# A change to a kernel

A Trainium2 kernel in raw Bass. Each change is traced through the code before it is run; then its result is given, and at the end why.

## The inputs

From the reference program:

~~~python
kernel_name = 'mk_rec_standalone_d1_rec_r8_e3acd2'
_drawn_inputs = setup_inputs
def setup_inputs(seed: int=0):
    np.random.seed(seed)
    _w = jnp.asarray
    def _rec_inputs():
        import jax
        import jax.numpy as jnp
        _rk = jax.random.key(seed)
        r_x0 = -0.000292821 + 1.00034 * jax.random.normal(jax.random.fold_in(_rk, 1), (512, 32, 64), jnp.float32)
        return r_x0
    r_x0 = _rec_inputs()
    def _L0_rec_setup():
        import jax, jax.numpy as jnp
        import numpy as np
        BATCH, FIELD, EMB = (256, 32, 64)
        LAYER_SIZES = [64, 64, 64]
        OUT_DIM = 1
        FINAL_DIM = sum(LAYER_SIZES)
        def _cin_layer(W, b, xk, x0):
            return jnp.einsum('ohm,bhd,bmd->bod', W, xk, x0) + b[None, :, None]
        key = jax.random.key(seed)
        ks = jax.random.split(key, 10)
        inp = {'x0': jax.random.normal(ks[0], (BATCH, FIELD, EMB), dtype=jnp.float32), 'W1': jax.random.normal(ks[1], (LAYER_SIZES[0], FIELD, FIELD), dtype=jnp.float32) * 0.05, 'b1': jax.random.normal(ks[2], (LAYER_SIZES[0],), dtype=jnp.float32) * 0.05, 'W2': jax.random.normal(ks[3], (LAYER_SIZES[1], LAYER_SIZES[0], FIELD), dtype=jnp.float32) * 0.05, 'b2': jax.random.normal(ks[4], (LAYER_SIZES[1],), dtype=jnp.float32) * 0.05, 'W3': jax.random.normal(ks[5], (LAYER_SIZES[2], LAYER_SIZES[1], FIELD), dtype=jnp.float32) * 0.05, 'b3': jax.random.normal(ks[6], (LAYER_SIZES[2],), dtype=jnp.float32) * 0.05, 'W_out': jax.random.normal(ks[7], (FINAL_DIM, OUT_DIM), dtype=jnp.float32) * 0.05, 'b_out': jax.random.normal(ks[8], (OUT_DIM,), dtype=jnp.float32) * 0.05}
        return inp
    _L0_rec_all = _L0_rec_setup()
    _L0_rec_in = {k: v for k, v in _L0_rec_all.items() if k in ('W1', 'b1', 'W2', 'b2', 'W3', 'b3', 'W_out', 'b_out')}
    del _L0_rec_all
    return {'r_x0': r_x0, 'L0_rec_W1': _L0_rec_in['W1'], 'L0_rec_b1': _L0_rec_in['b1'], 'L0_rec_W2': _L0_rec_in['W2'], 'L0_rec_b2': _L0_rec_in['b2'], 'L0_rec_W3': _L0_rec_in['W3'], 'L0_rec_b3': _L0_rec_in['b3'], 'L0_rec_W_out': _L0_rec_in['W_out'], 'L0_rec_b_out': _L0_rec_in['b_out']}
def setup_inputs(seed=0):
    import zlib
    import numpy as np
    out = dict(_drawn_inputs(seed))
    spreads = {}
    factors = {'L0_rec_b2': 6.441}
    for name, (base, spread) in spreads.items():
        noise = np.random.default_rng([zlib.crc32(name.encode()), seed]).standard_normal(out[name].shape)
        drawn = base * np.exp(spread * noise) if base else spread * noise
        out[name] = jnp.asarray(drawn.astype(out[name].dtype))
    for name, factor in factors.items():
        out[name] = (out[name] * factor).astype(out[name].dtype)
    return out
~~~

## The kernel

This version passes the check below. Parts that the changes do not touch are left out, as marked.

~~~python
from contextlib import ExitStack
import numpy as np
import concourse.bass as bass
from concourse import mybir
F32 = mybir.dt.float32
F32R = mybir.dt.float32r
ALU = mybir.AluOpType
ACT = mybir.ActivationFunctionType
AX_X = mybir.AxisListType.X
P = 128
FIELDS = 32
UNITS = 64
QUADS = P // FIELDS
BASE = 8
CC, DD, AC, AD = range(4)
TILES = 4
BANK = 512
KINDS = 4
MIX, MIX_HALF, EXCESS_C, EXCESS_D = range(4)
# ... lines 20 to 22 left out
def constants():
    row, col = np.arange(P)[:, None], np.arange(P)[None, :]
    is_x, is_square = row < 2 * FIELDS, col >= 2 * FIELDS
    def sums(index, fields, t):
# ... lines 27 to 29 left out
    first = np.where(row < 2 * FIELDS, sums(col, row, CC), sums(col, row, DD))
    rolls = np.concatenate([is_x & sums(col, row, t) for t in (CC, DD)] + [first], 1)
# ... lines 32 to 34 left out
    turns = np.concatenate([mix, *excess], 1)
# ... lines 36 to 39 left out
def build(nc, x, W1, b1, W2, b2, W3, b3, W_out, b_out, turns_in, rolls_in, picks_in, y):
    BATCH, _, EMB = x.shape
    BJ = 16
    COLS = BJ * EMB
    HALVES = COLS // BANK
    GRANULES = BATCH // (QUADS * BJ)
    CHUNKS = GRANULES * QUADS
    MM = FIELDS * FIELDS
    HALF = FIELDS // 2
    WIDE = FIELDS + HALF
    with ExitStack() as ctx:
        def sb(name, shape, dt=F32):
            return ctx.enter_context(nc.sbuf_tensor(name, shape, dt))
        def sem(name):
            return ctx.enter_context(nc.semaphore(name))
        acc = ctx.enter_context(nc.psum_tensor("acc", [P, 4, BANK], F32))
        sums = ctx.enter_context(nc.psum_tensor("sums", [P, 2, HALVES, BANK], F32))
        sb("unused", [P, 480])
        x_all = sb("x_all", [P, GRANULES * COLS])
        x_rep = sb("x_rep", [P, QUADS, COLS])
        parts = sb("parts", [P, 2, KINDS, COLS])
        stack = sb("stack", [P, QUADS, COLS], F32R)
        z = sb("z", [P, 2, 2, COLS])
        z_hi = sb("z_hi", [P, 2, TILES, COLS], F32R)
        z_lo = sb("z_lo", [P, 2, TILES, COLS], F32R)
        uv = sb("uv", [P, 2, COLS])
        w_hi = sb("w_hi", [P, TILES, P], F32R)
        w_lo = sb("w_lo", [P, TILES, P], F32R)
        rolls = sb("rolls", [P, 2, P], F32R)
        low_hi = sb("low_hi", [P, P], F32R)
        low_lo = sb("low_lo", [P, P], F32R)
        uv_sum = sb("uv_sum", [P, QUADS, GRANULES * BJ])
        x_sum = sb("x_sum", [P, GRANULES * BJ])
        turns = sb("turns", [P, 4, P])
        rolls_f = sb("rolls_f", [P, 3 * P])
        picks = sb("picks", [P, QUADS + 1, QUADS])
        cols = sb("cols", [P, 8])
        w3_col = sb("w3_col", [P, 1])
        v_w2 = sb("v_w2", [P, WIDE + 1])
# ... lines 79 to 88 left out
        ROW = 2 * FIELDS
        setup = x_all[:, 3 * COLS:]
        wg = setup[:, 0:WIDE * ROW]
        w3_sb = setup[:, 3 * MM:4 * MM]
        w2_sb = setup[:, 4 * MM:5 * MM]
        w1_sb = z[0:UNITS, 1, 0, 0:MM].rearrange("p (r c) -> p r c", c=FIELDS)
        rows = wg.rearrange("p (r c) -> p r c", c=ROW)
        def pair_weights(base, distances, transposed):
            step = ROW if transposed else 1
            first = base * (ROW + 1) + distances.start * step
            return bass.AP(wg.tensor, wg.offset + first, [list(wg.ap[0]), [step, len(distances)], [ROW + 1, FIELDS]])
        w3_in = [sem(f"w3_in{half}") for half in range(2)]
        w2_in, w1_in = [sem(f"w2_in{half}") for half in range(2)], sem("w1_in")
        w3_col_in, w2_col_in, cols_late_in, rolls_in_sb = sem("w3_col_in"), sem("w2_col_in"), sem("cols_late_in"), sem("rolls_in_sb")
        low_zero, table_in, rolls_ready = sem("low_zero"), sem("table_in"), sem("rolls_ready")
        v_done, v_copied, v_copied_low, v_whole = sem("v_done"), sem("v_copied"), sem("v_copied_low"), sem("v_whole")
        g_done, g_copied, g_copied_low, long_g = sem("g_done"), sem("g_copied"), sem("g_copied_low"), sem("long_g")
        wide_h, sym_done, low_done = sem("wide_h"), sem("sym_done"), sem("low_done")
        mix_in, excess_in, half_ready = sem("mix_in"), sem("excess_in"), sem("half_ready")
        first_rolls_in, rolls_zero, idle_zero = sem("first_rolls_in"), sem("rolls_zero"), sem("idle_zero")
        linear_done, linear_done_low = sem("linear_done"), sem("linear_done_low")
        first_turned, rest_turned, sq_copied = sem("first_turned"), sem("rest_turned"), sem("sq_copied")
        low_turned, first_hi, rest_hi = sem("low_turned"), sem("first_hi"), sem("rest_hi")
        first_ready, rest_ready = sem("first_ready"), sem("rest_ready")
        low_hi_done, low_ready = sem("low_hi_done"), sem("low_ready")
        x0_in, x_in = sem("x0_in"), sem("x_in")
        x0_hi_done, x_hi_done, x_lo_done = sem("x0_hi_done"), sem("x_hi_done"), sem("x_lo_done")
        sq_done, sq_hi_done, sq_lo_done = sem("sq_done"), sem("sq_hi_done"), sem("sq_lo_done")
        stack_in = [sem(f"stack_in{g}") for g in range(QUADS)]
        rep_in = [sem(f"rep_in{g}") for g in range(QUADS)]
        c_rolled, d_rolled = sem("c_rolled"), sem("d_rolled")
        ac_done, ad_done = sem("ac_done"), sem("ad_done")
        cc_hi, cc_full, cc_lo = sem("cc_hi"), sem("cc_full"), sem("cc_lo")
        dd_hi, dd_full, dd_lo = sem("dd_hi"), sem("dd_full"), sem("dd_lo")
        ac_hi, ac_lo, ad_hi, ad_lo = sem("ac_hi"), sem("ac_lo"), sem("ad_hi"), sem("ad_lo")
        HI = {CC: cc_hi, DD: dd_hi, AC: ac_hi, AD: ad_hi}
        LO = {CC: cc_lo, DD: dd_lo, AC: ac_lo, AD: ad_lo}
        used = [sem(f"{name}_used") for name in ("cc", "dd", "ac", "ad")]
        stack_used, half_done = sem("stack_used"), sem("half_done")
        uv_ready, summed, x_summed = sem("uv_ready"), sem("summed"), sem("x_summed")
        beta_ready, tail_ready, y_done, y_ready, y_out = (
            sem("beta_ready"), sem("tail_ready"), sem("y_done"), sem("y_ready"), sem("y_out"))
        def over_granules(engine, body):
            body(0, 0, True)
            with engine.Fori(0, (GRANULES - 4) // 2) as pair:
# ... lines 134 to 139 left out
        G_BANKS, G_FIELDS, SPAN = 4, FIELDS // 4, BANK * 4 // FIELDS
        g_psum = acc.rearrange("p a (b c) -> p a b c", c=SPAN)
        WIDTH = FIELDS
        v_psum = acc.rearrange("p (k a) (b c) -> p k (a b) c", k=2, c=WIDTH)
        low_bank = (1, 0, 3, 2)
        up, down = slice(0, UNITS), slice(UNITS, P)
        def x_cols(G):
            return x_all[:, bass.ds(G * COLS, COLS)]
        def flat(t):
# ... lines 149 to 154 stand in the diff
            def load_x(G, landed):
                sp.dma_start(x_cols(G).rearrange("p (j d) -> p j d", d=EMB),
                             x_dram[bass.ds(G, 1)].rearrange("o p j d -> (o p) j d")).then_inc(landed, 16)
            def rep(G, g):
# ... lines 159 to 167 stand in the diff
                            sp.wait_ge((x_lo_done, sq_hi_done, sq_lo_done)[k - 1], G + 1)
# ... lines 169 to 184 stand in the diff
            rep(0, 1)
# ... lines 186 to 196 stand in the diff
                    return
                def next_rep(g):
                    sp.wait_ge(ad_done, QUADS * G + g + 1)
                    sp.nop(nofuse=True)
                    rep(G + 1, g)
# ... lines 202 to 208 stand in the diff
                    load_x(G + 2, x_in)
                for g in range(QUADS):
                    next_rep(g)
                    next_stack(g)
            over_granules(sp, granule)
            sp.wait_ge(y_ready, 1)
            sp.dma_start(y.rearrange("(p g) o -> p (g o)", g=QUADS), y_sb[:]).then_inc(y_out, 16)
# ... lines 216 to 221 stand in the diff
            pool.dma_start(cols[:, 4:5], W_out[UNITS:3 * UNITS, :]).then_inc(cols_late_in, 16)
            pool.dma_start(cols[:, 5:6], b_out.rearrange("(p o) -> p o", o=1).to_broadcast((P, 1))).then_inc(cols_late_in, 16)
            pool.dma_start(cols[0:UNITS, 0:1], b1.rearrange("(p o) -> p o", o=1)).then_inc(cols_late_in, 16)
            pool.dma_start(cols[UNITS:P, 0:1], W_out[0:UNITS, :]).then_inc(cols_late_in, 16)
            def x_low(G, slot):
                pool.wait_ge(x_hi_done, G)
                nc.gpsimd.tensor_tensor(parts[:, slot, 1, :].bitcast(F32R), x_cols(G), parts[:, slot, 0, :],
                                        ALU.subtract).then_inc(x_lo_done, 1)
            def sq_low(G, slot):
# ... lines 231 to 240 stand in the diff
                pool.wait_ge(HI[t], n + 1)
                nc.gpsimd.tensor_tensor(z_lo[:, s, t, :], z[:, s, t - AC, :], z_hi[:, s, t, :].bitcast(F32),
                                        ALU.subtract).then_inc(LO[t], 1)
            def widen(rows_to, rows_from, cols_to, cols_from):
                nc.gpsimd.tensor_copy(rows[0:UNITS, rows_to, cols_to], w1_sb[:, rows_from, cols_from]).then_inc(wide_h, 1)
            pool.wait_ge(w1_in, 16)
            own, more = slice(0, FIELDS), slice(FIELDS, WIDE)
# ... lines 248 to 269 stand in the diff
                    n, s = QUADS * G + g + 1, (g + 1) % 2
# ... lines 271 to 290 stand in the diff
                nc.scalar.activation(parts[:, slot, 0, :].bitcast(F32R), x_cols(G), ACT.Copy).then_inc(x_hi_done, 1)
            def square_high(G, slot):
                nc.scalar.activation(parts[:, slot, 2, :].bitcast(F32R), x_cols(G), ACT.Square).then_inc(sq_hi_done, 1)
            def square_full(G, slot):
                nc.scalar.activation(parts[:, slot, 3, :], x_cols(G), ACT.Square).then_inc(sq_done, 1)
            def squared(n, s, t, first):
                read, rounded, whole = (ac_done, cc_hi, cc_full) if t == CC else (ad_done, dd_hi, dd_full)
                act.wait_ge(read, n + 1)
                if not first:
                    act.wait_ge(used[t], n - 1)
                bank = flat(sums[:, t, :, :])
                nc.scalar.activation(z_hi[:, s, t, :], bank, ACT.Square).then_inc(rounded, 1)
                nc.scalar.activation(bank, bank, ACT.Square).then_inc(whole, 1)
            def ac_high(n, s, first):
                act.wait_ge(ac_done, n + 1)
                if not first:
                    act.wait_ge(used[AC], n - 1)
                nc.scalar.activation(z_hi[:, s, AC, :], z[:, s, 0, :], ACT.Copy).then_inc(ac_hi, 1)
            def uv_out(c, s, first):
                act.wait_ge(used[AD], c + 1)
# ... lines 311 to 315 left out
            nc.scalar.activation(low[0:UNITS, 2:4, :], low[0:UNITS, 0:2, :], ACT.Square).then_inc(table_in, 1)
            act.wait_ge(v_done, 1)
            for at in (FIELDS, UNITS + FIELDS):
                some = slice(at, at + FIELDS)
                nc.scalar.activation(v_w2[some, 0:FIELDS], v_psum[FIELDS:UNITS, 1, :, 0], ACT.Copy).then_inc(v_copied_low, 1)
                nc.scalar.activation(v_w2[some, FIELDS:WIDE], v_psum[FIELDS:UNITS, 1, 0:HALF, 0], ACT.Copy).then_inc(v_copied_low, 1)
            act.wait_ge(v_copied, 4)
            act.wait_ge(v_copied_low, 4)
            nc.scalar.activation(v_rep[:], v_w2[up, 0:FIELDS].unsqueeze(1).to_broadcast((UNITS, QUADS, FIELDS)), ACT.Copy
                                 ).then_inc(v_whole, 1)
            act.wait_ge(d_rolled, 1)
            nc.scalar.activation(z_hi[:, 0, DD, :], flat(sums[:, DD, :, :]), ACT.Square).then_inc(dd_hi, 1)
            def q_weights(bank):
                some = slice(UNITS, UNITS + FIELDS)
                act.wait_ge(g_done, bank + 1)
                nc.scalar.activation(rows[some, G_FIELDS * bank:G_FIELDS * (bank + 1), 0:WIDE],
                                     g_psum[some, bank, :, 0:WIDE], ACT.Copy).then_inc(g_copied, 1)
                nc.scalar.activation(low[some, 0:2, G_FIELDS * bank:G_FIELDS * (bank + 1)],
                                     g_psum[some, bank, :, WIDE].unsqueeze(1).to_broadcast((FIELDS, 2, G_FIELDS)),
                                     ACT.Copy).then_inc(linear_done, 1)
            q_weights(0)
            q_weights(1)
            act.wait_ge(mix_in, 16)
# ... lines 339 to 359 stand in the diff
            act.wait_ge(wide_h, 4)
            act.wait_ge(g_copied, G_BANKS)
# ... lines 362 to 369 stand in the diff
            act.wait_ge(beta_ready, 1)
            def granule(G, slot, ahead):
                first, last = isinstance(G, int) and G == 0, isinstance(G, int) and G == GRANULES - 1
                for g in range(QUADS):
                    c = QUADS * G + g
                    n, s = c + 1, (g + 1) % 2
                    early = first and g == 0
                    more = not (last and g == QUADS - 1)
# ... lines 378 to 392 stand in the diff
                        x_high(G + 2, slot)
                        square_high(G + 2, slot)
            over_granules(act, granule)
            for h in range(HALVES):
                act.wait_ge(half_done, h + 1)
                if h == 0:
                    act.wait_ge(summed, CHUNKS - 2)
                nc.scalar.activation(uv[:, 1, h * BANK:(h + 1) * BANK], acc[:, 2 + h, :],
                                     ACT.Square, bias=beta[:, 1:2]).then_inc(uv_ready, 1)
        @block.vector
        def _(dve):
            def sum_x(G, g):
                if isinstance(G, int) and G == 0:
                    dve.wait_ge(x0_in, 16)
                else:
                    dve.wait_ge(x_in, 16 * G)
                some = BJ // QUADS
                nc.vector.tensor_reduce(x_sum[:, bass.ds(G * BJ + some * g, some)],
                                        x_all[:, bass.ds(G * COLS + some * EMB * g, some * EMB)].rearrange("p (j d) -> p j d", d=EMB),
                                        AX_X, ALU.add).then_inc(x_summed, 1)
            def product(n, N, ng, s, t, first):
                dve.wait_ge(c_rolled if t == AC else d_rolled, n + 1)
                if t == AC:
                    dve.wait_ge(rep_in[ng], 16 * QUADS * (N + 1))
                if not first:
                    dve.wait_ge(LO[t], n - 1)
                nc.vector.tensor_tensor(z[:, s, t - AC, :], flat(sums[:, t - AC, :, :]), x_rep[:, ng, :],
                                        ALU.mult).then_inc(ac_done if t == AC else ad_done, 1)
            def square_low(n, s, t):
                dve.wait_ge(cc_full if t == CC else dd_full, n + 1)
                nc.vector.tensor_tensor(z_lo[:, s, t, :], flat(sums[:, t, :, :]), z_hi[:, s, t, :].bitcast(F32),
                                        ALU.subtract).then_inc(LO[t], 1)
# ... lines 425 to 432 left out
            for at in (0, UNITS):
                some = slice(at, at + FIELDS)
# ... lines 435 to 437 left out
            some = slice(UNITS + FIELDS, P)
            for step in range(G_BANKS):
                bank = low_bank[step]
                dve.wait_ge(g_done, step + 1)
                nc.vector.tensor_copy(rows[some, G_FIELDS * bank:G_FIELDS * (bank + 1), 0:WIDE],
                                      g_psum[some, bank, :, 0:WIDE]).then_inc(g_copied_low, 1)
                nc.vector.tensor_copy(low[some, 0:2, G_FIELDS * bank:G_FIELDS * (bank + 1)],
                                      g_psum[some, bank, :, WIDE].unsqueeze(1).to_broadcast((FIELDS, 2, G_FIELDS))
                                      ).then_inc(linear_done_low, 1)
            def both_orders(to, base, distances):
                nc.vector.tensor_tensor(to, pair_weights(base, distances, False), pair_weights(base, distances, True),
                                        ALU.add).then_inc(sym_done, 1)
            dve.wait_ge(wide_h, 4)
            dve.wait_ge(g_copied, G_BANKS)
            dve.wait_ge(g_copied_low, G_BANKS)
            dve.wait_ge(long_g, 1)
            both_orders(sym[:, 0:8, :], BASE, range(1, 9))
            both_orders(sym[:, 8:15, :], 0, range(9, 16))
            nc.vector.tensor_copy(sym[:, 15:16, :], pair_weights(0, range(16, 17), False)).then_inc(sym_done, 1)
            dve.wait_ge(sym_done, 3)
            nc.vector.tensor_reduce(eight[:], sym[:, 8:16, :].rearrange("p s i -> p i s"), AX_X, ALU.add).then_inc(sym_done, 1)
            dve.wait_ge(first_hi, 1)
            nc.vector.tensor_tensor(w_lo[:, CC, :], acc[:, 3, 0:P], w_hi[:, CC, :].bitcast(F32), ALU.subtract).then_inc(first_ready, 1)
            dve.wait_ge(sym_done, 4)
# ... lines 462 to 478 stand in the diff
                    c, s = QUADS * G + g, g % 2
                    n, ns = c + 1, (g + 1) % 2
# ... lines 481 to 500 stand in the diff
                        dve.wait_ge(cols_late_in, 7 * 16)
                        dve.wait_ge(beta_ready, 1)
                        nc.vector.tensor_scalar(beta_pick[:], picks[:, QUADS, :], beta[:, 0:1], None, ALU.mult).then_inc(tail_ready, 1)
                        nc.vector.tensor_copy(b23[:], cols[:, 3:4].to_broadcast((P, P))).then_inc(tail_ready, 1)
                        nc.vector.tensor_scalar(w23[:], cols[:, 4:5].to_broadcast((P, QUADS)), float(EMB), None, ALU.mult
                                                ).then_inc(tail_ready, 1)
                    sum_x(G, g)
            over_granules(dve, granule)
            for h in range(HALVES):
                dve.wait_ge(uv_ready, CHUNKS + h)
                at = (GRANULES - 1) * BJ + h * BJ // HALVES
                nc.vector.tensor_reduce(uv_sum[:, QUADS - 1, at:at + BJ // HALVES],
                                        uv[:, 1, h * BANK:(h + 1) * BANK].rearrange("p (j d) -> p j d", d=EMB),
                                        AX_X, ALU.add).then_inc(summed, 1)
            dve.wait_ge(y_done, 1)
            nc.vector.tensor_scalar(y_sb[:], sums[:, 1, 0, 0:QUADS], cols[:, 5:6], None, ALU.add).then_inc(y_ready, 1)
        @block.tensor
        def _(pe):
            def roll(n, G, g, t, first):
                pe.wait_ge(stack_in[g], 16 * KINDS * (G + 1))
                if not first:
                    pe.wait_ge(LO[t], n)
                for h in range(HALVES):
                    mm = nc.tensor.matmul(sums[:, t, h, :], rolls[:, t, :],
                                          stack[:, g, h * BANK:(h + 1) * BANK], start=True, stop=True)
                mm.then_inc(c_rolled if t == CC else d_rolled, 1)
            w3_v = w3_sb.rearrange("p (h m) -> p m h", m=FIELDS)
            w2_v = w2_sb.rearrange("p (h m) -> p m h", m=FIELDS)
            pe.wait_ge(w3_col_in, 32)
            for half in range(2):
                pe.wait_ge(w3_in[half], 16)
            for m in range(FIELDS):
                nc.tensor.matmul(v_psum[0:FIELDS, 0, m, :], w3_v[up, m, :], w3_col[up, :].to_broadcast((UNITS, WIDTH)),
                                 start=True, stop=True)
# ... lines 535 to 546 stand in the diff
            pe.wait_ge(rep_in[0], 16 * QUADS)
            first_rolls(0)
            pe.wait_ge(w2_col_in, 32)
            pe.wait_ge(v_copied, 4)
            pe.wait_ge(v_copied_low, 4)
            for half in range(2):
                pe.wait_ge(w2_in[half], 16)
            for step in range(G_BANKS):
                for at in range(G_FIELDS):
                    nc.tensor.matmul(g_psum[UNITS:UNITS + FIELDS, step, at, 0:WIDE + 1], w2_v[up, G_FIELDS * step + at, :], v_w2[up, :],
                                     start=True, stop=True)
                    bank = low_bank[step]
                    mm = nc.tensor.matmul(g_psum[UNITS + FIELDS:P, bank, at, 0:WIDE + 1], w2_v[down, G_FIELDS * bank + at, :],
                                          v_w2[down, :], start=True, stop=True)
                mm.then_inc(g_done, 1)
            def stay_busy(times):
                for _ in range(times):
                    nc.tensor.matmul(acc[:, 0, :], idle[:, 0:P], idle[:], start=True, stop=True)
            pe.wait_ge(idle_zero, 1)
            pe.wait_ge(g_copied, 1)
            pe.wait_ge(linear_done, 1)
            pe.wait_ge(g_copied_low, 2)
            pe.wait_ge(linear_done_low, 2)
            stay_busy(4)
            pe.wait_ge(half_ready, 1)
            def turn(to, t):
                return nc.tensor.matmul(to, sym[:, QUADS * t:QUADS * (t + 1), :].rearrange("p k i -> p (k i)"),
                                        turns[:, MIX_HALF if t in (CC, DD) else MIX, :], start=True, stop=True)
            pe.wait_ge(linear_done, G_BANKS)
            pe.wait_ge(g_copied, G_BANKS)
            pe.wait_ge(linear_done_low, G_BANKS)
            pe.wait_ge(g_copied_low, G_BANKS)
            pe.wait_ge(sym_done, 1)
            turn(acc[:, 3, 0:P], CC).then_inc(first_turned, 1)
            pe.wait_ge(v_whole, 1)
# ... lines 582 to 588 stand in the diff
                    mm = turn(acc[:, 2, t * P:(t + 1) * P], t)
                mm.then_inc(rest_turned, 1)
            def turn_late():
                pe.wait_ge(excess_in, 16)
                pe.wait_ge(sq_copied, 2)
                pe.wait_ge(low_done, 1)
                nc.tensor.matmul(acc[:, 3, 2 * P:3 * P], low[:].rearrange("p k m -> p (k m)"), turns[:, MIX, :], start=True, stop=False)
                nc.tensor.matmul(acc[:, 3, 2 * P:3 * P], turns[:, EXCESS_C, :], w_sq[:, CC, :], start=False, stop=False)
                nc.tensor.matmul(acc[:, 3, 2 * P:3 * P], turns[:, EXCESS_D, :], w_sq[:, DD, :], start=False, stop=True).then_inc(low_turned, 1)
            def granule(G, slot, ahead):
                first, last = isinstance(G, int) and G == 0, isinstance(G, int) and G == GRANULES - 1
                for g in range(QUADS):
                    c, s = QUADS * G + g, g % 2
                    N, ng = following(G, g)
                    early = first and g == 0
# ... lines 604 to 614 stand in the diff
                        nc.tensor.matmul(out(h), w_hi[:, t, :], cut, start=start, stop=False)
                        nc.tensor.matmul(out(h), w_lo[:, t, :], cut, start=False, stop=False)
                    def rest(t, h):
                        return nc.tensor.matmul(out(h), w_hi[:, t, :], z_lo[:, s, t, h * BANK:(h + 1) * BANK],
                                                start=False, stop=t == AD)
                    def all_rounded(t, start=False):
                        pe.wait_ge(HI[t], c + 1)
                        for h in range(HALVES):
                            rounded(t, h, start)
                    def all_rest(t):
                        pe.wait_ge(LO[t], c + 1)
                        for h in range(HALVES):
                            mm = rest(t, h)
                        mm.then_inc(used[t], 1)
                    def tile(t):
# ... lines 630 to 642 stand in the diff
                        pe.wait_ge(cc_lo, 1)
                        pe.wait_ge(dd_lo, 1)
# ... lines 645 to 653 stand in the diff
                    if late:
# ... lines 655 to 666 stand in the diff
                        pe.wait_ge(stack_in[1], 16 * KINDS)
# ... lines 668 to 680 stand in the diff
                        pe.wait_ge(HI[AD], c + 1)
                        pe.wait_ge(LO[AD], c + 1)
                        for h in range(HALVES):
                            rounded(AD, h, False)
                            rest(AD, h).then_inc(half_done, 1)
                    else:
                        tile(AD)
            over_granules(pe, granule)
            pe.wait_ge(tail_ready, 3)
            pe.wait_ge(x_summed, CHUNKS)
            out = sums[:, 1, 0, 0:QUADS]
# ... lines 692 to 711 left out
~~~

## The check

Each version is built for the chip and then run in the instruction-level simulator with its race detector on. The run must end, and the outputs must be finite and agree with the reference within bounds. A version can fail by a data race, a semaphore race, a deadlock, NaN or inf, wrong values, a read of memory that it has not written, or a refusal by the build. The simulator fills memory that was never written with NaN and refuses most reads of bytes that still belong to an earlier tile.

## Change 1, to the kernel above

~~~diff
--- before.py
+++ after.py
@@ -149,6 +149,10 @@
             return t.rearrange("p a b -> p (a b)")
         idle = z_lo[:, 1, AD, 0:BANK]
         x_dram = x.rearrange("(G j g) m d -> G (g m) j d", j=BJ, g=QUADS)
+        w3_dram, w2_dram = W3.rearrange("o h m -> o (h m)"), W2.rearrange("o h m -> o (h m)")
+        def first_rep(queue, k):
+            queue.dma_start(x_rep[FIELDS * k:FIELDS * (k + 1), 0, :].rearrange("p (j d) -> p j d", d=EMB),
+                            x_dram[0][0:FIELDS]).then_inc(rep_in[0], 16)
         block = ctx.enter_context(nc.Block())
         @block.sync
         def _(sp):
@@ -159,9 +163,9 @@
                 for k in range(QUADS):
                     sp.dma_start(x_rep[FIELDS * k:FIELDS * (k + 1), g, :],
                                  x_all[FIELDS * g:FIELDS * (g + 1), bass.ds(G * COLS, COLS)]).then_inc(rep_in[g], 16)
-            def stack_kinds(G, g, slot):
+            def stack_kinds(G, g, slot, begins):
                 for k in range(KINDS):
-                    if g == 0:
+                    if begins:
                         if k == 0:
                             sp.wait_ge(*((x0_hi_done, 1) if isinstance(G, int) and G == 0 else (x_hi_done, G)))
                         else:
@@ -169,16 +173,12 @@
                         sp.nop(nofuse=True)
                     sp.dma_start(stack[FIELDS * k:FIELDS * (k + 1), g, :].bitcast(F32),
                                  parts[FIELDS * g:FIELDS * (g + 1), slot, k, :]).then_inc(stack_in[g], 16)
-            w3_dram, w2_dram = W3.rearrange("o h m -> o (h m)"), W2.rearrange("o h m -> o (h m)")
-            for half, some in enumerate((up, down)):
-                sp.dma_start(w3_sb[some, :], w3_dram[:, half * MM:(half + 1) * MM]).then_inc(w3_in[half], 16)
-            for some in (up, down):
-                sp.dma_start(v_w2[some, WIDE:WIDE + 1], W_out[UNITS:2 * UNITS, :]).then_inc(w2_col_in, 16)
-            for half, some in enumerate((up, down)):
-                sp.dma_start(w2_sb[some, :], w2_dram[:, half * MM:(half + 1) * MM]).then_inc(w2_in[half], 16)
-            sp.dma_start(rolls_f[:, 2 * P:], rolls_in[:, 2 * P:]).then_inc(first_rolls_in, 16)
+            sp.dma_start(w3_col[up, :], W_out[2 * UNITS:3 * UNITS, :]).then_inc(w3_col_in, 16)
+            sp.dma_start(w3_sb[up, :], w3_dram[:, 0:MM]).then_inc(w3_in[0], 16)
+            for k in range(QUADS // 2):
+                first_rep(sp, k)
+            sp.dma_start(w2_sb[up, :], w2_dram[:, 0:MM]).then_inc(w2_in[0], 16)
             sp.dma_start(w1_sb.rearrange("p r c -> p (r c)"), W1.rearrange("o h m -> o (h m)")).then_inc(w1_in, 16)
-            sp.dma_start(turns[:, MIX, :], turns_in[:, 0:P]).then_inc(mix_in, 16)
             sp.dma_start(rolls_f[up, 0:2 * P], rolls_in[up, 0:2 * P]).then_inc(rolls_in_sb, 16)
             sp.wait_ge(x0_in, 16)
             sp.nop(nofuse=True)
@@ -186,11 +186,10 @@
             load_x(1, x_in)
             sp.dma_start(turns[:, EXCESS_C:, :].rearrange("p t c -> p (t c)"), turns_in[:, P:]).then_inc(excess_in, 16)
             rep(0, 2)
-            stack_kinds(0, 0, 0)
-            stack_kinds(0, 2, 0)
             rep(0, 3)
-            stack_kinds(0, 1, 0)
-            stack_kinds(0, 3, 0)
+            stack_kinds(0, 2, 0, True)
+            for g in (0, 1, 3):
+                stack_kinds(0, g, 0, False)
             def granule(G, slot, ahead):
                 first, last = isinstance(G, int) and G == 0, isinstance(G, int) and G == GRANULES - 1
                 if last:
@@ -202,7 +201,7 @@
                 def next_stack(g):
                     sp.wait_ge(stack_used, QUADS * G + g + 1)
                     sp.nop(nofuse=True)
-                    stack_kinds(G + 1, g, 1 - slot)
+                    stack_kinds(G + 1, g, 1 - slot, g == 0)
                 sp.wait_ge(x_in, 16 * (G + 1))
                 sp.nop(nofuse=True)
                 if ahead:
@@ -216,6 +215,8 @@
             sp.wait_ge(y_out, 16)
         @block.gpsimd
         def _(pool):
+            for some in (up, down):
+                pool.dma_start(v_w2[some, WIDE:WIDE + 1], W_out[UNITS:2 * UNITS, :]).then_inc(w2_col_in, 16)
             pool.dma_start(picks[:].rearrange("p a b -> p (a b)"), picks_in).then_inc(cols_late_in, 16)
             pool.dma_start(cols[0:UNITS, 3:4], b2.rearrange("(p o) -> p o", o=1)).then_inc(cols_late_in, 16)
             pool.dma_start(cols[UNITS:P, 3:4], b3.rearrange("(p o) -> p o", o=1)).then_inc(cols_late_in, 16)
@@ -231,10 +232,9 @@
                 pool.wait_ge(sq_done, G + 1)
                 nc.gpsimd.tensor_tensor(parts[:, slot, 3, :].bitcast(F32R), parts[:, slot, 3, :], parts[:, slot, 2, :],
                                         ALU.subtract).then_inc(sq_lo_done, 1)
-            def ad_high(n, s, first):
+            def ad_high(n, s):
                 pool.wait_ge(ad_done, n + 1)
-                if not first:
-                    pool.wait_ge(used[AD], n - 1)
+                pool.wait_ge(used[AD], n - 1)
                 pool.nop(nofuse=True)
                 nc.gpsimd.tensor_copy(z_hi[:, s, AD, :], z[:, s, 1, :]).then_inc(ad_hi, 1)
             def low_of(n, s, t):
@@ -248,22 +248,18 @@
             for rows_to, rows_from in ((own, own), (more, slice(0, HALF))):
                 widen(rows_to, rows_from, own, own)
                 widen(rows_to, rows_from, more, slice(0, HALF))
+            pool.wait_ge(g_copied, 2)
+            pool.wait_ge(g_copied_low, 2)
+            nc.gpsimd.tensor_copy(rows[down, FIELDS:WIDE, 0:WIDE], rows[down, 0:HALF, 0:WIDE]).then_inc(long_g, 1)
+            pool.wait_ge(sym_done, 6)
+            low_of(0, 0, AC)
             pool.wait_ge(x0_in, 16)
             nc.gpsimd.tensor_copy(parts[:, 0, 0, :].bitcast(F32R), x_cols(0)).then_inc(x0_hi_done, 1)
             pool.wait_ge(x0_hi_done, 1)
             nc.gpsimd.tensor_tensor(parts[:, 0, 1, :].bitcast(F32R), x_cols(0), parts[:, 0, 0, :],
                                     ALU.subtract).then_inc(x_lo_done, 1)
-            pool.wait_ge(x_lo_done, 1)
-            pool.wait_ge(g_copied, 2)
-            pool.wait_ge(g_copied_low, 2)
-            nc.gpsimd.tensor_copy(rows[down, FIELDS:WIDE, 0:WIDE], rows[down, 0:HALF, 0:WIDE]).then_inc(long_g, 1)
-            pool.wait_ge(ac_done, 1)
-            pool.wait_ge(long_g, 1)
-            nc.gpsimd.tensor_copy(z_hi[:, 0, AC, :], z[:, 0, 0, :]).then_inc(ac_hi, 1)
-            pool.wait_ge(sym_done, 6)
-            low_of(0, 0, AC)
+            low_of(0, 0, AD)
             sq_low(0, 0)
-            low_of(0, 0, AD)
             def granule(G, slot, ahead):
                 first, last = isinstance(G, int) and G == 0, isinstance(G, int) and G == GRANULES - 1
                 for g in range(QUADS):
@@ -271,20 +267,23 @@
                     if last and g == QUADS - 1:
                         continue
                     low_of(n, s, AC)
-                    ad_high(n, s, first and g == 0)
+                    if not (first and g < 2):
+                        ad_high(n, s)
                     low_of(n, s, AD)
-                    if first and g == 1:
-                        sq_low(1, 1)
+                    if first and g < 2:
+                        (x_low, sq_low)[g](1, 1)
                     if g >= 2 and ahead:
                         (x_low, sq_low)[g - 2](G + 2, slot)
             over_granules(pool, granule)
         @block.scalar
         def _(act):
-            for some in (up, down):
-                act.dma_start(w3_col[some, :], W_out[2 * UNITS:3 * UNITS, :]).then_inc(w3_col_in, 16)
-            for k in range(QUADS):
-                act.dma_start(x_rep[FIELDS * k:FIELDS * (k + 1), 0, :].rearrange("p (j d) -> p j d", d=EMB),
-                              x_dram[0][0:FIELDS]).then_inc(rep_in[0], 16)
+            act.dma_start(w3_col[down, :], W_out[2 * UNITS:3 * UNITS, :]).then_inc(w3_col_in, 16)
+            act.dma_start(w3_sb[down, :], w3_dram[:, MM:2 * MM]).then_inc(w3_in[1], 16)
+            act.dma_start(rolls_f[:, 2 * P:], rolls_in[:, 2 * P:]).then_inc(first_rolls_in, 16)
+            for k in range(QUADS // 2, QUADS):
+                first_rep(act, k)
+            act.dma_start(w2_sb[down, :], w2_dram[:, MM:2 * MM]).then_inc(w2_in[1], 16)
+            act.dma_start(turns[:, MIX, :], turns_in[:, 0:P]).then_inc(mix_in, 16)
             act.dma_start(x_cols(0).rearrange("p (j d) -> p j d", d=EMB), x_dram[0]).then_inc(x0_in, 16)
             def x_high(G, slot):
                 act.wait_ge(x_in, 16 * G)
@@ -339,21 +338,21 @@
             nc.scalar.activation(turns[:, MIX_HALF, :], turns[:, MIX, :], ACT.Copy, scale=0.5).then_inc(half_ready, 1)
             q_weights(2)
             q_weights(3)
-            act.wait_ge(ac_done, 1)
-            nc.scalar.activation(z_hi[:, 0, CC, :], flat(sums[:, CC, :, :]), ACT.Square).then_inc(cc_hi, 1)
+            ac_high(0, 0, True)
             act.wait_ge(first_turned, 1)
             nc.scalar.activation(w_hi[:, CC, :], acc[:, 3, 0:P], ACT.Copy).then_inc(first_hi, 1)
+            nc.scalar.activation(z_hi[:, 0, CC, :], flat(sums[:, CC, :, :]), ACT.Square).then_inc(cc_hi, 1)
             nc.scalar.activation(flat(sums[:, CC, :, :]), flat(sums[:, CC, :, :]), ACT.Square).then_inc(cc_full, 1)
+            act.wait_ge(rest_turned, 1)
+            nc.scalar.activation(flat(w_hi[:, DD:, :]), acc[:, 2, P:], ACT.Copy).then_inc(rest_hi, 1)
+            act.wait_ge(ad_done, 1)
+            nc.scalar.activation(flat(sums[:, DD, :, :]), flat(sums[:, DD, :, :]), ACT.Square).then_inc(dd_full, 1)
+            nc.scalar.activation(z_hi[:, 0, AD, :], z[:, 0, 1, :], ACT.Copy).then_inc(ad_hi, 1)
             act.wait_ge(x0_in, 16)
             square_high(0, 0)
-            act.wait_ge(rest_turned, 1)
-            nc.scalar.activation(flat(w_hi[:, DD:, :]), acc[:, 2, P:], ACT.Copy).then_inc(rest_hi, 1)
             square_full(0, 0)
             act.wait_ge(first_ready, 1)
             nc.scalar.activation(w_sq[:, CC, :], acc[:, 3, 0:P], ACT.Copy).then_inc(sq_copied, 1)
-            act.wait_ge(ad_done, 1)
-            nc.scalar.activation(flat(sums[:, DD, :, :]), flat(sums[:, DD, :, :]), ACT.Square).then_inc(dd_full, 1)
-            nc.scalar.activation(z_hi[:, 0, AD, :], z[:, 0, 1, :], ACT.Copy).then_inc(ad_hi, 1)
             act.wait_ge(rest_ready, 1)
             nc.scalar.activation(w_sq[:, DD, :], acc[:, 2, P:2 * P], ACT.Copy).then_inc(sq_copied, 1)
             act.wait_ge(table_in, 1)
@@ -362,8 +361,6 @@
             act.wait_ge(g_copied_low, G_BANKS)
             nc.scalar.activation(low[:, 2:4, :], pair_weights(0, range(0, 1), False).to_broadcast((P, 2, FIELDS)), ACT.Copy
                                  ).then_inc(low_done, 1)
-            act.wait_ge(rolls_in_sb, 16)
-            nc.scalar.activation(rolls[up].rearrange("p t c -> p (t c)"), rolls_f[up, 0:2 * P], ACT.Copy).then_inc(rolls_ready, 1)
             act.wait_ge(low_turned, 1)
             nc.scalar.activation(low_hi[:], acc[:, 3, 2 * P:3 * P], ACT.Copy).then_inc(low_hi_done, 1)
             nc.scalar.activation(beta[:], acc[:, 2, 0:2], ACT.Copy).then_inc(beta_ready, 1)
@@ -378,15 +375,21 @@
                     if more:
                         squared(n, s, CC, early)
                         ac_high(n, s, early)
-                    if first and g < 2:
-                        act.wait_ge(x_in, 16)
-                        (square_high, square_full)[g](1, 1)
+                    if first and g == 1:
+                        square_full(1, 1)
+                        act.wait_ge(stack_used, 1)
                     if not early:
                         uv_out(c - 1, s, first and g < 3)
                     if g == 3 and ahead:
                         square_full(G + 2, slot)
                     if more:
                         squared(n, s, DD, early)
+                    if early:
+                        act.wait_ge(rolls_in_sb, 16)
+                        nc.scalar.activation(rolls[up].rearrange("p t c -> p (t c)"), rolls_f[up, 0:2 * P], ACT.Copy
+                                             ).then_inc(rolls_ready, 1)
+                        x_high(1, 1)
+                        square_high(1, 1)
                     if g == 2 and ahead:
                         for quad in range(QUADS):
                             act.wait_ge(stack_in[quad], 16 * KINDS * (G + 1))
@@ -462,17 +465,17 @@
             wrap = FIELDS - BASE
             nc.vector.tensor_tensor(sym[:, 7, 0:wrap], sym[:, 7, 0:wrap], eight[:, BASE:], ALU.subtract).then_inc(sym_done, 1)
             nc.vector.tensor_tensor(sym[:, 7, wrap:], sym[:, 7, wrap:], eight[:, 0:BASE], ALU.subtract).then_inc(sym_done, 1)
-            square_low(0, 0, CC)
             dve.wait_ge(dd_hi, 1)
             product(0, 0, 0, 0, AD, True)
             dve.wait_ge(rest_hi, 1)
             nc.vector.tensor_tensor(flat(w_lo[:, DD:, :]), acc[:, 2, P:], flat(w_hi[:, DD:, :]).bitcast(F32),
                                     ALU.subtract).then_inc(rest_ready, 1)
-            dve.wait_ge(x_in, 16)
-            nc.vector.tensor_copy(parts[:, 1, 0, :].bitcast(F32R), x_cols(1)).then_inc(x_hi_done, 1)
-            dve.wait_ge(x_hi_done, 1)
-            nc.vector.tensor_tensor(parts[:, 1, 1, :].bitcast(F32R), x_cols(1), parts[:, 1, 0, :],
-                                    ALU.subtract).then_inc(x_lo_done, 1)
+            square_low(0, 0, CC)
+            def ad_high(n, s):
+                dve.wait_ge(ad_done, n + 1)
+                if n > 1:
+                    dve.wait_ge(used[AD], n - 1)
+                nc.vector.tensor_copy(z_hi[:, s, AD, :], z[:, s, 1, :]).then_inc(ad_hi, 1)
             def granule(G, slot, ahead):
                 first, last = isinstance(G, int) and G == 0, isinstance(G, int) and G == GRANULES - 1
                 for g in range(QUADS):
@@ -481,20 +484,25 @@
                     N, ng = following(G, g)
                     early = first and g == 0
                     more = not (last and g == QUADS - 1)
-                    if early:
+                    if first and g < 2:
                         square_low(c, s, DD)
                     if more:
                         product(n, N, ng, ns, AC, early)
-                    if not early:
+                    if not (first and g < 2):
                         square_low(c, s, DD)
                     if early:
+                        product(n, N, ng, ns, AD, early)
+                        ad_high(n, ns)
                         dve.wait_ge(low_hi_done, 1)
                         dve.wait_ge(beta_ready, 1)
                         nc.vector.tensor_tensor(low_lo[:], acc[:, 3, 2 * P:3 * P], low_hi[:].bitcast(F32), ALU.subtract
                                                 ).then_inc(low_ready, 1)
-                    if more:
+                        square_low(n, ns, CC)
+                    elif more:
                         square_low(n, ns, CC)
                         product(n, N, ng, ns, AD, early)
+                        if first and g == 1:
+                            ad_high(n, ns)
                     if not early:
                         sum_uv(c - 1, ns, G if g else G - 1, (g + 3) % 4)
                     if not more:
@@ -535,12 +543,12 @@
                 mm = nc.tensor.matmul(v_psum[FIELDS:UNITS, 1, m, :], w3_v[down, m, :], w3_col[down, :].to_broadcast((UNITS, WIDTH)),
                                       start=True, stop=True)
             mm.then_inc(v_done, 1)
-            def first_rolls(n):
+            def first_rolls(g):
                 for t in (CC, DD):
                     for h in range(HALVES):
                         k = HALVES * t + h
                         some = slice(FIELDS * k, FIELDS * (k + 1))
-                        mm = nc.tensor.matmul(sums[:, t, h, :], rolls_f[some, 2 * P:], x_rep[some, n, h * BANK:(h + 1) * BANK],
+                        mm = nc.tensor.matmul(sums[:, t, h, :], rolls_f[some, 2 * P:], x_rep[some, g, h * BANK:(h + 1) * BANK],
                                               start=True, stop=True)
                     mm.then_inc(c_rolled if t == CC else d_rolled, 1)
             pe.wait_ge(first_rolls_in, 16)
@@ -582,7 +590,7 @@
             pe.wait_ge(cols_late_in, 7 * 16)
             nc.tensor.matmul(acc[:, 2, 0:1], v_rep[:].rearrange("p g m -> p (g m)"), cols[0:UNITS, 3:4], start=True, stop=True)
             nc.tensor.matmul(acc[:, 2, 1:2], turns[:, MIX, :], cols[:, 0:1], start=True, stop=True)
-            stay_busy(2)
+            stay_busy(3)
             def turn_rest():
                 pe.wait_ge(sym_done, 6)
                 for t in (DD, AC, AD):
@@ -604,11 +612,11 @@
                     final = last and g == QUADS - 1
                     def out(h):
                         return acc[:, 2 * s + h, :]
-                    def lows(start):
+                    def lows(start, g=g, s=s):
                         for h in range(HALVES):
                             cut = stack[:, g, h * BANK:(h + 1) * BANK]
-                            nc.tensor.matmul(out(h), low_hi[:], cut, start=start, stop=False)
-                            mm = nc.tensor.matmul(out(h), low_lo[:], cut, start=False, stop=False)
+                            nc.tensor.matmul(acc[:, 2 * s + h, :], low_hi[:], cut, start=start, stop=False)
+                            mm = nc.tensor.matmul(acc[:, 2 * s + h, :], low_lo[:], cut, start=False, stop=False)
                         mm.then_inc(stack_used, 1)
                     def rounded(t, h, start):
                         cut = z_hi[:, s, t, h * BANK:(h + 1) * BANK]
@@ -630,13 +638,13 @@
                         all_rounded(t)
                         all_rest(t)
                     if early:
+                        turn_rest()
                         pe.wait_ge(first_ready, 1)
                         all_rounded(CC, True)
-                        turn_rest()
-                        all_rest(CC)
                         pe.wait_ge(rest_ready, 1)
                         all_rounded(DD)
                         all_rounded(AC)
+                        all_rest(CC)
                         all_rest(AC)
                         all_rest(DD)
                         pe.wait_ge(rep_in[1], 16 * QUADS)
@@ -645,9 +653,6 @@
                         first_rolls(1)
                         turn_late()
                         all_rounded(AD)
-                        pe.wait_ge(low_ready, 1)
-                        pe.wait_ge(stack_in[0], 16 * KINDS)
-                        lows(False)
                         all_rest(AD)
                         continue
                     late = first and g == 1
@@ -655,12 +660,15 @@
                         pe.wait_ge(rolls_zero, 1)
                         pe.wait_ge(rolls_ready, 1)
                         pe.wait_ge(beta_ready, 1)
+                        pe.wait_ge(low_ready, 1)
                         all_rounded(CC, True)
                         all_rounded(AC)
                         all_rest(CC)
-                        roll(c + 1, N, ng, CC, False)
                         all_rounded(DD)
                         all_rest(AC)
+                        roll(c + 1, N, ng, CC, False)
+                        pe.wait_ge(stack_in[0], 16 * KINDS)
+                        lows(False, 0, 0)
                         all_rest(DD)
                         roll(c + 1, N, ng, DD, False)
                         all_rounded(AD)
@@ -668,13 +676,19 @@
                         lows(False)
                         all_rest(AD)
                         continue
-                    if not final:
+                    from_x = first and g == QUADS - 1
+                    if not (final or from_x):
                         roll(c + 1, N, ng, CC, False)
                     pe.wait_ge(uv_ready, c - 1)
                     lows(True)
                     tile(CC)
                     tile(AC)
-                    if not final:
+                    if from_x:
+                        pe.wait_ge(rep_in[0], 16 * QUADS * 2)
+                        pe.wait_ge(cc_lo, c + 1)
+                        pe.wait_ge(dd_lo, c + 1)
+                        first_rolls(0)
+                    elif not final:
                         roll(c + 1, N, ng, DD, False)
                     tile(DD)
                     if final:
~~~

### Trace

1. Hunks in order.
- `first_rep` added; `w3_dram`/`w2_dram` moved out.
- `stack_kinds` gains `begins`.
- SP preamble shares its loads with ACT and Pool: `w3_col`, `w3_sb`, `w2_sb`, `x_rep` slot 0, `turns`, `rolls_f`. First `stack` fill order becomes 2, 0, 1, 3.
- Pool: `w2_col_in` loads; `ad_high` no longer used for n=1,2; preamble reordered; `x_low(1,1)` moved here.
- ACT: chunk 0 `ac_hi`, `ad_hi` and squares reordered; `x_high(1,1)` and the `rolls` copy moved into g=0.
- DVE: `square_low` moved, new `ad_high` for n=1,2, granule 1 preparation removed.
- PE: `turn_rest` first, `lows` takes g and s, chunk 0's lows move to chunk 1, and `from_x` replaces the rolls of chunk 4 by `first_rolls(0)`.

2. Preamble loads. `w3_col_in` gets one 16 from SP and one from ACT, and PE waits for 32. `rep_in[0]` gets 2×16 from SP and 2×16 from ACT, and PE waits for 64. Each of `w3_in[half]` and `w2_in[half]` gets one 16. `w2_col_in` gets 32 from Pool. All totals are full, so arrival order is immaterial.

3. `stack_kinds(0, 2, 0, True)` waits for `x0_hi_done` 1, then `x_lo_done`, `sq_hi_done` and `sq_lo_done` at 1. Each producer writes all 128 partitions of `parts[:, 0, k]`. Do groups 0, 1 and 3 need waits of their own? No: they are issued by SP after these waits.

4. Deadlock in chunk 0? PE `turn_rest` needs `sym_done` 6, and DVE reaches that after `first_hi` 1, which ACT gives after `first_turned`. ACT then passes `rest_turned`, gives `rest_hi`, and waits for `ad_done` 1, from the DVE product that precedes DVE's `rest_hi` wait. DVE gives `rest_ready` and `cc_lo`. Pool gives `ac_lo` after `ac_hi` 1 and `sym_done` 6. DVE's early `square_low(0, 0, DD)` gives `dd_lo`. PE continues through `first_rolls(1)`, `turn_late` and AD. No cycle is seen.

5. Granule 1 preparation. ACT `x_high(1,1)` waits `x_in` 16 and raises `x_hi_done` to 1. Pool `x_low(1,1)` waits for that 1 and takes `x_lo_done` to 2. `square_high` takes `sq_hi_done` to 2, `square_full` takes `sq_done` to 2, and Pool `sq_low(1,1)` follows. SP's granule 1 thresholds 1, 2, 2, 2 are met. ACT's `stack_used` 1 comes from PE in chunk 1 after items that, of ACT's work, need only what it did earlier, so nothing stalls there.

6. Who increments `ad_hi` now? n=0: ACT, `z_hi[:, 0, AD, :] ... then_inc(ad_hi, 1)`. n=1 and 2: DVE `ad_high`. n≥3: Pool. The waits at value 1 are Pool's `low_of(0, 0, AD)` (`pool.wait_ge(HI[t], n + 1)`) and PE's `all_rounded(AD)` in chunk 0. Can DVE's n=1 increment arrive before ACT's n=0 increment?

7. Predecessors of DVE `ad_high(1, 1)`: `ad_done` 2, from `product(1,...,AD,True)`, which waits `d_rolled` 2. PE raises that in `first_rolls(1)`, which stands before `all_rounded(AD)`. PE's waits before it in chunk 0 are `sym_done`, `first_ready`, `cc_hi`, `rest_ready`, `dd_hi`, `ac_hi`, `cc_lo`, `ac_lo`, `dd_lo` and `rep_in[1]`. The latest ACT fact among them is `dd_full` 1, through DVE's `dd_lo`. On ACT, the `ad_hi` activation is the instruction after `dd_full`, so `dd_full` says nothing of its completion. `ac_lo` comes from Pool before Pool waits for `ad_hi`. DVE has no `used[AD]` wait at n=1 (`if n > 1`). No path remains.

8. The removed arrangement had that path: Pool passed `low_of(0, 0, AD)`, hence `ad_hi` 1, before its own `ad_high` for n=1. Moving n=1 to DVE drops it. The two increments are unordered, and DVE's can satisfy the waits for 1 while `z_hi[:, 0, AD]` is unfinished. That is a semaphore race in chunk 0.

9. Later handovers of `ad_hi`. DVE's n=2 copy precedes its `product(3,...,AD)`, and Pool's n=3 copy waits `ad_done` 4, so that handover is ordered. `ac_hi` is now raised by ACT alone.

10. `from_x` at G=0, g=3, c=3. `first_rolls(0)` needs granule 1's `x_rep` slot 0: `rep_in[0]` at 128. The `cc_lo` and `dd_lo` waits at 4 match those `roll` had for reusing `sums`. The four row tiles write four different banks, so no row-tile collision arises.

11. What went with the skipped `roll(4, 1, 0, ...)`? Its `pe.wait_ge(stack_in[g], 16 * KINDS * (G + 1))`, that is `stack_in[0]` at 128. At G=1, g=0, PE runs `roll(5,...)` with `stack_in[1]` at 128, then `uv_ready` at 3, then `lows(True)`, reading `stack[:, 0]`. No printed PE line waits for `stack_in[0]` at 128 before that read. ACT's loop over `stack_in` at G=0 asks for 64 only. Slot 0's DMAs are issued earlier on the same queue, but the Trainium skill's DMA page says completion is not FIFO per issuing engine and that only the full semaphore count shows landing. This is a data race in chunk 4.

12. Chunk 1's moved `lows(False, 0, 0)` has `stack_in[0]` at 64 and `low_ready` 1. It accumulates into `acc` banks 0 and 1, and ACT holds `uv_out(0)` behind `stack_used` 1, so the sum is complete when read. `uv_ready` cannot come before that, and sound order holds here.

13. Two faults stand. The `ad_hi` one involves chunk 0's waits and is met first. The missing `stack_in[0]` wait comes in chunk 4 and would be reported as a data race if the first were tolerated. The forecast is a semaphore race on `ad_hi`.

Verdict before the run: it fails with a semaphore race (chance of passing: 7 in 100).

### Result

The version failed with a semaphore race.

~~~text
SemaphoreRace: DVE (I-1327) increments semaphore 169:ad_hi from 1 to 2 and is not ordered after Pool (I-526)'s wait for it >= 1, which can be met by Activation (I-826) (incremented it to 1) and also by this update: on hardware the wait may pass after either.
~~~

## Trying a fix

Steps 7 and 8 found this: DVE (I-1327) is `ad_high` at n=1, Activation (I-826) the chunk 0 copy, Pool (I-526) `low_of(0, 0, AD)`. DVE must wait for `ad_hi` at 1. Step 11's lost `stack_in[0]` wait returns, and a cycle over `dd_lo` 4 is cut.

~~~diff
--- before.py
+++ after.py
@@ -474,4 +474,5 @@
             def ad_high(n, s):
                 dve.wait_ge(ad_done, n + 1)
+                dve.wait_ge(ad_hi, n)
                 if n > 1:
                     dve.wait_ge(used[AD], n - 1)
@@ -485,9 +486,9 @@
                     early = first and g == 0
                     more = not (last and g == QUADS - 1)
-                    if first and g < 2:
+                    if first and g != 2:
                         square_low(c, s, DD)
                     if more:
                         product(n, N, ng, ns, AC, early)
-                    if not (first and g < 2):
+                    if not (first and g != 2):
                         square_low(c, s, DD)
                     if early:
@@ -700,4 +701,6 @@
                     else:
                         tile(AD)
+                    if from_x:
+                        pe.wait_ge(stack_in[0], 16 * KINDS * 2)
             over_granules(pe, granule)
             pe.wait_ge(tail_ready, 3)
~~~

DVE's update now follows ACT's counted one; ACT needs only `ad_done` 1 there. In chunk 3, PE wanted `dd_lo` 4 before `c_rolled` 5, while DVE wanted `c_rolled` 5 before giving `dd_lo` 4; taking `square_low` first needs only `dd_full` 4, already on its way. The `stack_in[0]` wait at 128 depends on `stack_used` 1, from chunk 1. Chunk 0's lows after a `stop` and left-out lines remain risks. Chance of passing: 76 in 100.

The patched version stopped with an error in the simulator.

~~~text
RuntimeError: I-2120: start=False matmul into acc outside an open accumulation group in that PSUM bank (none started, already stopped, or the data belongs to another group): missing start=True?
~~~

### A second try, on top of the first

The first try's cause held: the `ad_hi` race is gone, and a fault it hid now shows. The message names a `start=False` matmul into `acc` outside an open group. The printed code has one such place: chunk 0's `all_rest(AD)` passes `stop=t == AD` on banks 0 and 1, and chunk 1 then runs `lows(False, 0, 0)` into those banks. The change moved chunk 0's `lows` behind that stop; before, it stood ahead of `all_rest(AD)`. Chunk 1's `start=True` goes to banks 2 and 3, so it opens nothing there. Chunk 0's AD rest must leave both groups open, and the last low matmul of each bank must close them, before `stack_used` lets ACT read. Moving `lows` back would undo the change's intent.

~~~diff
--- before.py
+++ after.py
@@ -614,9 +614,9 @@
                     def out(h):
                         return acc[:, 2 * s + h, :]
-                    def lows(start, g=g, s=s):
+                    def lows(start, g=g, s=s, stop=False):
                         for h in range(HALVES):
                             cut = stack[:, g, h * BANK:(h + 1) * BANK]
                             nc.tensor.matmul(acc[:, 2 * s + h, :], low_hi[:], cut, start=start, stop=False)
-                            mm = nc.tensor.matmul(acc[:, 2 * s + h, :], low_lo[:], cut, start=False, stop=False)
+                            mm = nc.tensor.matmul(acc[:, 2 * s + h, :], low_lo[:], cut, start=False, stop=stop)
                         mm.then_inc(stack_used, 1)
                     def rounded(t, h, start):
@@ -626,5 +626,5 @@
                     def rest(t, h):
                         return nc.tensor.matmul(out(h), w_hi[:, t, :], z_lo[:, s, t, h * BANK:(h + 1) * BANK],
-                                                start=False, stop=t == AD)
+                                                start=False, stop=t == AD and not early)
                     def all_rounded(t, start=False):
                         pe.wait_ge(HI[t], c + 1)
@@ -670,5 +670,5 @@
                         roll(c + 1, N, ng, CC, False)
                         pe.wait_ge(stack_in[0], 16 * KINDS)
-                        lows(False, 0, 0)
+                        lows(False, 0, 0, True)
                         all_rest(DD)
                         roll(c + 1, N, ng, DD, False)
~~~

Banks 0 and 1 stay open from chunk 0's `all_rounded(CC, True)` to the low matmuls in chunk 1, and each closes once. Between them other groups in `acc` write only banks 2 and 3. `uv_out(0)` still waits for `stack_used` 1, after the close, and every other chunk has `early` false and keeps its stop on AD. Semaphore counts do not change. What remains at risk is later code that this error kept from running, chunk 3 and its cut cycle included. Chance of passing: 80 in 100.

The patched version passed the check.

The pass confirms the patches together; no hunk was run alone, nor was the patched version run on a chip. It cures the race and gives up DVE's freedom to copy ahead of ACT. "DVE must wait" is too strong: a semaphore of ACT's own would do. "Step 11's lost `stack_in[0]` wait returns" mends no fault: `stack_in[1]` >= 128 already covers slot 0, so that wait, like `ad_hi` at n=2, is surplus.

## Why change 1 failed

The rule comes from the message and the simulator: an increment that a `>=` wait does not count, and that could meet it in place of one it counted, must be ordered after that wait or after the increments that the wait counted. Before the change, Pool itself issued chunk 1's copy, after `low_of(0, 0, AD)`.

On a chip nothing printed in the failing version makes Pool wait for ACT's write, so `z_lo` could be formed from unfinished data. ACT's long head start makes that unlikely; not run.

The first try uncovered a second fault: the simulator takes a `start=False` matmul, written as these are, only into a group that no `stop=True` has closed. On trn2, the Trainium skill's PSUM page says, the last-matmul flag has no observable effect, so this one concerns the simulator's rule rather than the sums. The stop flags of the second try only quiet the check: on trn2 the sums are the same without them.

The chunk 3 cycle was found in the code and never run: a wait placed ahead of a roll must not need an instruction queued behind a wait for that roll.

The trace in hindsight. The forecast was right; steps 7 and 8 decided it.

Step 8's "DVE's can satisfy the waits for 1" is too wide as to data: before its AD wait PE passes `sq_copied` 2 in `turn_late`, which ACT issues after the `ad_hi` activation. Pool's read is the exposed one.

Step 11's "This is a data race in chunk 4" does not hold. Each `stack` DMA spans 32 partitions, so 16 engines carry it, and the Trainium skill's DMA page says each engine's semaphore write lands after all its earlier writes. Slot 0's DMAs are issued before slot 1's, so PE's `stack_in[1]` >= 128 covers slot 0.

Step 12's order of semaphores holds, but it did not look at the stop flag that `all_rest(AD)` sets before the moved `lows`. Step 10 matched `dd_lo` 4 without tracing DVE's order. Step 13's "Two faults stand" therefore miscounts: its second falls, and the closed group and the chunk 3 deadlock are missing.

To carry over. When one of several increments of a shared semaphore moves to another engine, check that the new one is ordered after each wait that the earlier increment meets, or after that increment. When a PE wait moves ahead of a roll, trace whether its producer is queued behind a wait for that same roll. When accumulating matmuls move, check where their group is stopped.
